# A change to a kernel

A Trainium2 kernel in raw Bass. Each change is traced through the code before it is run; then its result is given, and at the end why.

## The inputs

From the reference program:

~~~python
kernel_name = 'mk_audio_tower_d1_tok_audfeat512_r4_6a5901'
~~~

The reference program's inputs, by name, type and shape:

~~~text
x: float32 [64, 750, 32]
L0_tok_W: float32 [128, 512]
L0_tok_b: float32 [128]
L0_attn_w_qkv: float32 [1536, 128]
L0_attn_reattn_w: float32 [8, 8]
L0_attn_ln_g: float32 [8]
L0_attn_ln_b: float32 [8]
L0_attn_w_out: float32 [128, 512]
L0_attn_b_out: float32 [128]
L0_ffn_gate_w: float32 [8, 128]
L0_ffn_w1: float32 [8, 128, 128]
L0_ffn_b1: float32 [8, 128]
L0_ffn_w2: float32 [8, 128, 128]
L0_ffn_b2: float32 [8, 128]
L0_ffn_sw1: float32 [128, 128]
L0_ffn_sb1: float32 [128]
L0_ffn_sw2: float32 [128, 128]
L0_ffn_sb2: float32 [128]
~~~

## The kernel

This version passes the check below. Parts that the changes do not touch are left out, as marked.

~~~python
from contextlib import ExitStack
import numpy as np
import concourse.bass as bass
from concourse import mybir
F32 = mybir.dt.float32
F32R = mybir.dt.float32r
ALU = mybir.AluOpType
ACT = mybir.ActivationFunctionType
AX_X = mybir.AxisListType.X
B, T, C = 64, 750, 32
PATCH, STRIDE = 16, 8
D = 128
N = (T - PATCH) // STRIDE + 1
HEADS, DH = 8, 64
E = 8
SLOTS = 4
NG = B // SLOTS
W = SLOTS * N
NS = 96
PAIRS = STRIDE * C
NP2 = N + 1
KT = PATCH * C // D
IC = 16
CHUNKS = 6
STARTS = [0, 15, 30, 46, 61, 76]
HALF = CHUNKS // 2
LN_EPS = 1e-5
N_ROUTE = 18
COPY = 32
COPIES = 3
ROWS_CT = (COPIES - 1) * COPY + E
# ... lines 32 to 63 stand in the diff
LAST = NG + 2
def exists(n, count):
    return not isinstance(n, int) or 0 <= n < count
def present(step, G):
    if isinstance(step, tuple):
        kind, s = step
        return exists(SLOTS * G + s - BEHIND[kind], B)
    return exists(G + LAG[step], NG)
ORDER_0 = [
    ("dots", 0), ("max", 0), "XE", ("exa", 0), ("exb", 0), ("inv", 0), "XO", "V2", ("dots", 1), ("max", 1),
    ("exa", 1), ("mix", 1), "shift", ("sq", 1), ("exb", 1), ("inv", 1), "TK", ("rstd", 1), "TH", ("dots", 2),
    ("max", 2), ("scale", 1), "NH", "V3", ("exa", 2), ("exb", 2), ("mix", 2), ("sq", 2), ("dots", 3), ("inv", 2),
    ("max", 3), "TX", ("av", 2), ("rstd", 2), ("scale", 2), "XS", "Y0", "Y1", "Y2", ("exa", 3), "Y3", ("mix", 3),
    ("ev", 2), ("sq", 3), "BS", "Y4", "Y5", ("av", 3), ("exb", 3), ("inv", 3), ("ev", 3), "Y6", ("rstd", 3), "Y7",
# ... lines 78 to 97 stand in the diff
        return ORDER_0
# ... lines 99 to 107 stand in the diff
        return more + sum(BANK.get(other) == BANK[step] for other in SETUP[:SETUP.index(step)])
    total = more + sum(BANK.get(other) == BANK[step] for other in LAYOUT)
    same = [other for other in FILLS if BANK[other] == BANK[step]]
    ahead = [LAG[other] + (FILLS.index(other) < FILLS.index(step)) for other in same]
# ... lines 112 to 114 left out
    if isinstance(G, int) and G >= END:
        total += sum(min(NG, END + LAG[other]) for other in same)
        return total + sum(BANK.get(other) == BANK[step] for other, _ in TAIL[:TAIL.index((step, G))])
    if isinstance(G, int):
# ... lines 119 to 125 stand in the diff
        def split(name, shape):
            return sb(name + "_hi", shape, F32R), sb(name + "_lo", shape, F32R)
        def sem(name):
            return ctx.enter_context(nc.semaphore(name))
        ps_dots = ctx.enter_context(nc.psum_tensor("ps_dots", [128, 2, 512], F32))
        ps_mix = ctx.enter_context(nc.psum_tensor("ps_mix", [128, 2, 512], F32))
        ps_av = ctx.enter_context(nc.psum_tensor("ps_av", [128, 512], F32))
        ps_fill = [ctx.enter_context(nc.psum_tensor(f"ps_fill{k}", [128, 512], F32)) for k in range(NBANK)]
        ident = sb("ident", [128, 128])
        rev = sb("rev", [N, SLOTS, E])
        eps = sb("eps", [128, SLOTS])
        ones = sb("ones", [128, SLOTS])
# ... lines 138 to 142 left out
        b2_sb = sb("b2_sb", [2 * COPY + E, 128])
# ... lines 144 to 154 left out
        M = sb("M", [128, 128])
        vecT = sb("vecT", [128, 32])
# ... lines 157 to 163 stand in the diff
        xo = split("xo", [128, SLOTS, NP2])
        hT = sb("hT", [128, SLOTS, N])
# ... lines 166 to 169 left out
        rstd = [sb(f"rstd{k}", [N, SLOTS]) for k in range(2)]
# ... lines 171 to 174 left out
        bias = sb("bias", [128, SLOTS])
# ... lines 176 to 183 left out
        sq = sb("sq", [N, CHUNKS, HEADS, IC])
# ... lines 185 to 187 left out
        lnvar = sb("lnvar", [N, CHUNKS, IC])
        arstd = sb("arstd", [N, CHUNKS, IC])
# ... lines 190 to 195 stand in the diff
        exl = sb("exl", [N, SLOTS, E])
        key1 = sb("key1", [N, SLOTS, E])
        hot1 = sb("hot1", [N, SLOTS, E])
        rest = sb("rest", [N, SLOTS, E])
        key2 = sb("key2", [N, SLOTS, E])
        hot2 = sb("hot2", [N, SLOTS, E])
# ... lines 202 to 207 stand in the diff
            flat = buffer.rearrange("p e w -> p (e w)")
            return flat[:, 128 * first:128 * (first + count)].rearrange("p (k m) -> p k m", m=128)
        ex_rows, probs_rows = [m[:, :, :, :].rearrange("p a c n -> p a (c n)") for m in (ex, probs)]
        w1_sb = blocks(act1[:, :, :], 0, E + 1)
        w2_sb = blocks(act1[:, :, :], E + 1, E + 1)
# ... lines 213 to 218 left out
        filled = [sem(f"filled{k}") for k in range(NBANK)]
        emptied = [sem(f"emptied{k}") for k in range(NBANK)]
# ... lines 221 to 224 left out
        experts_loaded = sem("experts_loaded")
# ... lines 226 to 235 left out
        prep = sem("prep")
# ... lines 237 to 256 left out
        xsum_ready = sem("xsum_ready")
        high_ready = [sem(f"high_ready{k}") for k in range(3)]
# ... lines 259 to 267 stand in the diff
            (s_hi, s_lo), (m_hi, m_lo) = stationary, moving
            nc.tensor.matmul(out, s_hi, m_hi, start=start, stop=False)
            nc.tensor.matmul(out, s_hi, m_lo, start=False, stop=False)
            return nc.tensor.matmul(out, s_lo, m_hi, start=False, stop=stop)
        def at_least(eng, s, value):
            if isinstance(value, int) and value <= 0:
                return
            eng.wait_ge(s, value)
        def wait_filled(eng, step, G=0):
            at_least(eng, filled[BANK[step]], fills_before(step, G, 1))
        def wait_emptied(eng, step, G=0):
            if step in LAYOUT or present(step, G):
                at_least(eng, emptied[BANK[step]], fills_before(step, G, 1))
        def wait_free(eng, step, G=0):
            at_least(eng, emptied[BANK[step]], fills_before(step, G))
        def wait_read(eng, G, earlier, step=None):
# ... lines 284 to 287 left out
            last = {BANK[step]: (position(step, 0), 0, step)} if step else {}
# ... lines 289 to 297 left out
        def chunked(ps):
            whole = ps[:, 0:W]
# ... lines 300 to 307 left out
        def weight_parts(step):
# ... lines 309 to 311 left out
            return hi[:, pick_heads, :], lo[:, pick_heads, :], scale
        def low_units(eng, step, G):
            k = int(step[1])
            two = slice(2 * k, min(2 * k + 2, E + 1))
# ... lines 316 to 323 stand in the diff
            def iteration(G):
                for step in order(G):
                    if present(step, G):
# ... lines 327 to 344 left out
        def _(sp):
# ... lines 346 to 365 left out
            sp.dma_start(ident[:, :], ident_dram).then_inc(ident_loaded, 16)
            sp.wait_ge(xin_cleared, 1)
            load(0)
            for dst, src in first:
                sp.dma_start(dst, src).then_inc(first_loaded, 16)
            sp.dma_start(qkv[:, :, :], w_qkv.rearrange("(c p) d -> p c d", p=128)).then_inc(qkv_loaded, 16)
            for dst, src in consts:
                sp.dma_start(dst, src).then_inc(consts_loaded, 16)
            sp.dma_start(w1_sb[:, 0:E, :], w1.rearrange("e h f -> h e f")).then_inc(experts_loaded, 16)
            sp.dma_start(w1_sb[:, E, :], sw1).then_inc(experts_loaded, 16)
            sp.dma_start(w2_sb[:, 0:E, :], w2.rearrange("e f h -> f e h")).then_inc(experts_loaded, 16)
            sp.dma_start(w2_sb[:, E, :], sw2).then_inc(experts_loaded, 16)
            def do(step, G):
# ... lines 379 to 384 stand in the diff
                                 ostage[:, :, :]).then_inc(stored, 16)
            run(sp, do)
            sp.wait_ge(stored, 16 * NG)
        @block.tensor
        def _(pe):
# ... lines 390 to 392 left out
            def transposes(step, G, pieces):
                for o, i, d in pieces:
                    last = pe.transpose(o, i, d)
                last.then_inc(filled[BANK[step]], 1)
            def prepare(step):
# ... lines 398 to 407 left out
                if step == "pM":
                    wait_emptied(pe, "pO")
                ps = fill(step)
                columns = [ps[:, 128 * k:128 * k + 128] for k in range(4)]
                if step in ("pT", "pV", "pO"):
                    src = {"pT": tok_nat, "pV": wv_g, "pO": wo_nat}[step]
                    transposes(step, 0, [(columns[k], src[:, k, :], ident[:, :]) for k in range(4)])
                elif step in ("pA0", "pA1"):
                    half = int(step[2])
                    rows = slice(DH * half, DH * half + DH)
# ... lines 418 to 423 stand in the diff
                else:
                    for k in range(4):
                        last = pe.matmul(ps[:, 0:128], qkv[:, 8 + k, :], woTb[:, k, :], start=(k == 0), stop=(k == 3))
                    last.then_inc(filled[BANK["pM"]], 1)
            def attention(kind, b, s):
                if kind == "dots":
                    g = G_of[0]
                    wait_read(pe, g, [("Y6", 1), ("Y7", 1)])
                    pe.wait_ge(xT_ready, g + 1)
                    at_least(pe, exp_ready, b)
                    for c in range(CHUNKS):
                        o = NS * (c % HALF)
                        last = pe.matmul(ps_dots[:, c // HALF, o:o + NS],
# ... lines 437 to 439 left out
                elif kind == "mix":
# ... lines 441 to 444 left out
                    for c in range(CHUNKS):
                        o = 128 * (c % HALF)
                        last = pe.matmul(ps_mix[0:N, c // HALF, o:o + 128], probs[:, (s - 1) % 2, c, :],
                                         mixk[:, :, :].rearrange("p g i -> p (g i)"), start=True, stop=True)
                    last.then_inc(mix_ready, 1)
                else:
                    pe.wait_ge(aT_ready, b + 1)
                    at_least(pe, oT_ready, b)
                    for g in range(HEADS):
                        o = DH * (g % 2)
                        last = pe.matmul(ps_av[o:o + DH, NS * (g // 2):NS * (g // 2) + NS],
# ... lines 456 to 459 left out
            def do(step, G):
# ... lines 461 to 484 left out
                if step == "CT":
                    pe.wait_ge(route, N_ROUTE * (g + 1))
                if step == "RT" and isinstance(G, int):
                    pe.wait_ge(experts_loaded, 64)
                    pe.wait_ge(experts_ready, 3)
                operands = {
                    "TK": [("XE", 0), ("XO", 0)],
                    "TH": [("TK", 0)],
                    "TH2": [("OP", 0)],
                    "TX": [("TH", 0)],
                    "TX2": [("TH2", 0)],
                    "Y0": [("TX", 0)],
# ... lines 497 to 503 stand in the diff
                ps = bank(step)
                done = filled[BANK[step]]
                if step in ("XE", "XO"):
# ... lines 507 to 509 left out
                elif step == "TK":
                    for k in range(KT):
                        rows = [m[:, :, k // 2:k // 2 + N] for m in (xe, xo)[k % 2]]
                        last = products(ps[:, 0:W], [w[:, k, :] for w in tokT], rows, k == 0, k == KT - 1)
                    last.then_inc(done, 1)
# ... lines 515 to 529 left out
                elif step == "BS":
                    pe.matmul(ps[:, 0:SLOTS], M[:, :], xsum[:, :], start=True, stop=True).then_inc(done, 1)
                elif step == "OP":
                    for k in range(4):
                        last = products(ps[:, 0:W], [w[:, k, :] for w in woT_split], [m[:, k, :, :] for m in oT],
                                        k == 0, k == 3)
                    last.then_inc(done, 1)
                elif step == "RT":
                    for s in range(SLOTS):
                        last = products(ps[0:N, E * s:E * s + E], [m[:, N * s:N * s + N] for m in x2T],
                                        [w[:, :] for w in gateT])
                    last.then_inc(done, 1)
                elif step == "CT":
                    transposes(step, G, [(ps[:, N * s:N * s + NS], combine[:, s, :], ident[0:NS, 0:NS])
                                         for s in range(SLOTS)])
# ... lines 545 to 563 stand in the diff
                                            [m[:, e, :] for m in act1_split], False,
                                            unit == units[-1] and e == min(2 * k + 1, E))
                    last.then_inc(done, 1)
# ... lines 567 to 571 left out
        def _(act):
            def empty(step, G, dst, src, **kw):
                wait_filled(act, step, G)
                act.activation(dst, src, kw.pop("func", ACT.Copy), **kw).then_inc(emptied[BANK[step]], 1)
            def softmax_exp(b, s, half):
# ... lines 577 to 579 left out
                for c in range(HALF * half, HALF * half + HALF):
                    o = NS * (c % HALF)
                    last = act.activation(ex[:, s % 2, c, :], ps_dots[:, c // HALF, o:o + N],
# ... lines 583 to 599 left out
            def prepare(step):
                if step in SPLIT_STEPS:
                    hi, _, scale = weight_parts(step)
# ... lines 603 to 606 left out
            def do(step, G):
# ... lines 608 to 620 left out
                g = G + LAG[step]
                if step == "R2":
                    act.wait_ge(route, N_ROUTE * g + 2)
# ... lines 624 to 631 stand in the diff
                    return
                ps = bank(step)
                if step in ("XE", "XO"):
# ... lines 635 to 637 left out
                elif step == "TK":
                    at_least(act, shifted, G + 1)
                    empty(step, G, hT[:, :, :].rearrange("p s n -> p (s n)"), ps[:, 0:W], func=ACT.Identity,
                          bias=vecT[:, 10:11])
                elif step == "TX":
                    wait_filled(act, step, G)
                    act.activation(xT_split[0][:, :], ps[:, 0:W], ACT.Copy).then_inc(high_ready[0], 1)
                elif step == "TX2":
                    wait_filled(act, step, G)
                    act.activation(x2T[0][:, :], ps[:, 0:W], ACT.Copy).then_inc(high_ready[1], 1)
                elif step == "CT":
                    wait_filled(act, step, G)
                    act.activation(combT[0:ROWS_CT, :], ps[0:ROWS_CT, 0:W], ACT.Copy).then_inc(high_ready[2], 1)
                elif step in ("Y0", "Y2", "Y4", "Y6"):
# ... lines 652 to 667 stand in the diff
            run(act, do, prepare)
        @block.vector
        def _(dve):
            def empty(step, G, dst, src):
                wait_filled(dve, step, G)
                dve.tensor_copy(dst, src).then_inc(emptied[BANK[step]], 1)
            dve.wait_ge(pool_consts, 1)
            steps = [0]
            def halves(hi, lo, value):
                dve.tensor_copy(hi, value).then_inc(halved, 1)
# ... lines 678 to 680 left out
            def prepare(step):
                if step == "prepW":
                    dve.wait_ge(qkv_loaded, 16)
                    dve.wait_ge(consts_loaded, 16 * N_CONSTS)
                    for half in range(2):
                        rows = slice(DH * half, DH * half + DH)
                        last = dve.tensor_tensor(wv_g[rows, :, :], qkv[rows, 8:12, :],
                                                 lng[rows, half::2].unsqueeze(2).broadcast_to([DH, 4, 128]),
                                                 ALU.mult)
                    last.then_inc(wv_g_ready, 1)
                if step == "pO":
                    dve.wait_ge(weight_high, SPLIT_STEPS.index(step) + 1)
                    for half in range(2):
                        rows = slice(DH * half, DH * half + DH)
                        dve.tensor_tensor(woTb[rows, :, :], by4(bank(step)[rows, :]),
                                          lnb[rows, half::2].unsqueeze(2).broadcast_to([DH, 4, 128]), ALU.mult)
                if step in SPLIT_STEPS:
                    hi, lo, scale = weight_parts(step)
                    dve.wait_ge(weight_high, SPLIT_STEPS.index(step) + 1)
                    dve.scalar_tensor_tensor(out=lo, in0=by4(bank(step)[:, :]), scalar=scale, in1=hi.bitcast(F32),
                                             op0=ALU.mult, op1=ALU.subtract).then_inc(emptied[BANK[step]], 1)
# ... lines 702 to 707 stand in the diff
                    dve.tensor_copy(M[:, :], bank("pM")[:, 0:128]).then_inc(emptied[BANK["pM"]], 1)
                if step == "prepX":
                    dve.tensor_reduce(mixmean[:, 0:1], mixw[:, :], AX_X, ALU.add).then_inc(prep, 1)
                    dve.tensor_reduce(diag16[:, :], ident[:, :].rearrange("p (h i) -> p i h", i=IC), AX_X, ALU.add)\
                       .then_inc(prep, 1)
                    dve.wait_ge(prep, 2)
                    dve.tensor_scalar(mixmean[:, 1:2], mixmean[:, 0:1], 1.0 / HEADS, None, ALU.mult).then_inc(prep, 1)
                    dve.wait_ge(prep, 3)
                    dve.tensor_scalar(mixc[:, :], mixw[:, :], mixmean[:, 1:2], None, ALU.subtract).then_inc(prep, 1)
                    dve.wait_ge(prep, 4)
                    dve.tensor_tensor(mixk[:, :, :], diag16[:, :].unsqueeze(1).broadcast_to([128, HEADS, IC]),
# ... lines 719 to 734 stand in the diff
                ps = bank(step)
                wait_filled(dve, step, G)
                for s in range(SLOTS):
                    last = dve.bn_stats(stats[k][:, s, :], ps[0:N, 128 * s:128 * s + 128])
                last.then_inc(stats_ready[k], 1)
                dve.wait_ge(stats_ready[k], g + 1)
                dve.memset(scratch[:, :], 0.0)
                for s in range(SLOTS):
                    last = dve.bn_aggr(mv[k][:, s, :], stats[k][:, s, :])
                last.then_inc(mv_ready[k], 1)
            def norm_apply(k, step, G):
# ... lines 746 to 748 left out
                for s in range(SLOTS):
                    last = dve.tensor_scalar(xn[k][0:N, s, :], ps[0:N, 128 * s:128 * s + 128], mv[k][:, s, 0:1],
                                             rstd[k][:, s:s + 1], ALU.subtract, ALU.mult)
                last.then_inc(emptied[BANK[step]], 1)
            def routing(step, G):
# ... lines 754 to 766 left out
                elif step == "R2":
# ... lines 768 to 774 left out
                    link(dve.tensor_tensor(key1[:, :, :], rest[:, :, :], wide(top[:, 2, :]), ALU.is_equal))
                    link(dve.tensor_tensor(key2[:, :, :], key1[:, :, :], rev[:, :, :], ALU.mult))
                    link(dve.tensor_reduce(top[:, 3, :], key2[:, :, :], AX_X, ALU.max))
# ... lines 778 to 783 stand in the diff
                    link(dve.tensor_reduce(top[:, 5, :], key1[:, :, :], AX_X, ALU.add))
# ... lines 785 to 793 stand in the diff
                dve.wait_ge(dots_ready, b + 1)
                at_least(dve, exp_ready, b)
# ... lines 796 to 802 left out
            def scale_mixed(b, s):
# ... lines 804 to 807 left out
                scale = arstd[:, :, :].rearrange("p (a c) i -> p a c i", a=2)
# ... lines 809 to 818 left out
            def do(step, G):
                if isinstance(step, tuple):
# ... lines 821 to 828 left out
                    if kind == "ev":
                        dve.wait_ge(oT_high, b + 1)
                        hi, lo = [m[:, :, (s - 2) % SLOTS, :] for m in oT]
                        dve.tensor_tensor(lo, values(), hi.bitcast(F32), ALU.subtract).then_inc(oT_ready, 1)
# ... lines 833 to 840 stand in the diff
                       .then_inc(xsum_ready, 1)
                if step in ("NH", "NH2"):
                    k = int(step == "NH2")
# ... lines 844 to 850 left out
                elif step in ("XE", "XO"):
                    dve.wait_ge(patch_high, 2 * g + 1 + (step == "XO"))
                    hi, lo = [m[:, :, :] for m in (xe if step == "XE" else xo)]
                    dve.tensor_tensor(lo, patches(ps), hi.bitcast(F32), ALU.subtract)\
                       .then_inc(emptied[BANK[step]], 1)
                elif step == "V1":
                    empty(step, G, v_sb[:, 1, :], ps[0:N, :])
# ... lines 858 to 864 stand in the diff
                        last = dve.scalar_tensor_tensor(out=h2T[:, s, :], in0=ps[:, N * s:N * s + N],
                                                        scalar=bias_old[:, s:s + 1], in1=hT_old[:, s, :],
                                                        op0=ALU.add, op1=ALU.add)
                    last.then_inc(emptied[BANK[step]], 1)
                elif step in ("TX", "TX2"):
                    hi, lo = xT_split if step == "TX" else x2T
                    dve.wait_ge(high_ready[int(step == "TX2")], g + 1)
                    dve.tensor_tensor(lo[:, :], ps[:, 0:W], hi[:, :].bitcast(F32), ALU.subtract)\
                       .then_inc(emptied[BANK[step]], 1)
                elif step == "BS":
                    at_least(dve, shifted, G + 1)
                    if isinstance(G, int) and G == FIRST:
                        wait_emptied(dve, "pB")
                    wait_filled(dve, step, G)
                    dve.tensor_scalar(bias[:, :], ps[:, 0:SLOTS], vecT[:, 11:12], None, ALU.add)\
                       .then_inc(emptied[BANK[step]], 1)
                elif step == "CT":
                    dve.wait_ge(high_ready[2], g + 1)
# ... lines 883 to 898 stand in the diff
        def _(pool):
            pool.memset(xin[:, :, :], 0.0).then_inc(xin_cleared, 1)
            pool.memset(minus_half[:, :], -0.5)
            for tile in xn:
                pool.memset(tile[:, :, :], 0.0)
# ... lines 904 to 909 stand in the diff
            pool.memset(eps[:, :], LN_EPS).then_inc(pool_consts, 1)
            pool.wait_ge(pool_consts, 1)
            def prepare(step):
                if step == "prepE":
                    pool.wait_ge(experts_loaded, 64)
                    for n, ((hi, lo), raw) in enumerate([(w1_split, w1_sb), (w2_split, w2_sb)]):
                        pool.tensor_scalar(hi[:, :, :], raw, 1.0, 0.0, ALU.mult, ALU.add).then_inc(experts_high, 1)
# ... lines 917 to 919 left out
            def do(step, G):
# ... lines 921 to 941 left out
                if step == "XS":
                    g = G + LAG[step]
                    wait_emptied(pool, "TX", G)
# ... lines 945 to 952 stand in the diff
                    pool.wait_ge(mv_ready[k], g + 1)
                    pool.tensor_tensor(vare[k][:, :], mv[k][:, :, 1], eps[0:N, :], ALU.add)\
# ... lines 955 to 958 left out
                if step == "shift":
                    wait_read(pool, G, [("OP", 0), ("TK", 1), ("BS", 1)])
# ... lines 961 to 966 left out
def kernel(**inputs):
# ... lines 968 to 970 left out
    arrays, args = {}, []
    for name in _INS:
        a = np.ascontiguousarray(inputs[name])
        arrays[f"in_{name}"] = a
        args.append(nc.dram_tensor(f"in_{name}", a.shape, mybir.dt.from_np(a.dtype), kind="ExternalInput").ap())
    consts = {"ident": np.eye(128, dtype=np.float32),
              "rev": np.broadcast_to(np.arange(E, 0, -1, dtype=np.float32), (N, SLOTS, E)).copy()}
# ... lines 978 to 983 stand in the diff
    return r.results[0]["out_0"]
~~~

## The check

Each version is built for the chip and then run in the instruction-level simulator with its race detector on. The run must end, and the outputs must be finite and agree with the reference within bounds. A version can fail by a data race, a semaphore race, a deadlock, NaN or inf, wrong values, a read of memory that it has not written, or a refusal by the build. The simulator fills memory that was never written with NaN and refuses most reads of bytes that still belong to an earlier tile. The race detector takes semaphore waits and drains, with what follows from them, as order. Queue order serves between TensorE's matmuls and transposes, except in the row-tile case below; on another engine it does not order a compute instruction's write after an earlier compute instruction's read, whatever the distance. It also counts as data races, when nothing orders them, two engines on one PSUM bank and 32-partition quadrant, reads included; two matmuls from different row tiles of one tiling mode into one bank and quadrant; and two Pool instructions in which different Q7 cores both read or both write the same 16 partitions, the cores being counted from each operand's start partition. A wait on an engine's compute instruction covers its earlier compute instructions. Most reads of SBUF or PSUM bytes last written under another tensor's name are refused, padding included.

## Change 1, to the kernel above

~~~diff
--- before.py
+++ after.py
@@ -32,32 +32,29 @@
 BEHIND = {"dots": 0, "max": 0, "exa": 0, "exb": 0, "inv": 0, "mix": 1, "sq": 1, "rstd": 1, "scale": 1,
           "av": 2, "ev": 2}
 STEPS = [
-    ("dots", 0), "Z0", ("max", 0), "Z1", "Z2", "Z3", "Z4", "C0", ("mix", 0), ("exa", 0), ("sq", 0), "C1", "C2",
-    ("exb", 0), ("inv", 0), ("av", 0), ("ev", 0), "Z5", "C3", "C4", ("dots", 1), "C5", "H0", ("rstd", 0),
-    ("scale", 0), "Z6", ("max", 1), "Z7", "H2", "Z8", "C6", "C7", "H1", "H4", "H3", ("av", 1), "V2", "XE",
-    ("ev", 1), "XO", ("exa", 1), ("mix", 1), ("exb", 1), "YF", ("sq", 1), "OP", "shift", ("rstd", 1), ("scale", 1),
-    ("inv", 1), "TK", "TH2", ("dots", 2), ("max", 2), ("exa", 2), "TH", "NH2", ("mix", 2), ("exb", 2), ("av", 2),
-    ("ev", 2), "NH", ("sq", 2), "V3", "TX2", ("dots", 3), ("max", 3), "TX", ("rstd", 2), ("inv", 2), "RT", "V0",
-    "Y0", ("scale", 2), "Y1", "XS", "Y2", ("exa", 3), "Y3", "R2", "Y4", "OT", ("mix", 3), "Y5", "R3", ("sq", 3),
-    "Y6", "BS", ("exb", 3), ("av", 3), ("rstd", 3), "Y7", "V1", ("inv", 3), "CT", ("ev", 3), ("scale", 3),
+    ("dots", 0), ("max", 0), ("mix", 0), ("exa", 0), ("sq", 0), ("exb", 0), "Z8", "CT", "Z0", ("inv", 0), ("av", 0),
+    ("ev", 0), ("dots", 1), ("rstd", 0), ("scale", 0), ("max", 1), "Z1", "Z2", "H0", "Z3", "Z4", "H1", "Z5", "Z6",
+    "Z7", "H2", ("av", 1), "V2", "XE", ("ev", 1), "XO", ("exa", 1), ("mix", 1), ("exb", 1), ("sq", 1), "OP", "shift",
+    ("rstd", 1), ("scale", 1), ("inv", 1), "H3", "H4", "TK", "TH2", "YF", "hold", ("dots", 2), ("max", 2),
+    ("exa", 2), "TH", "NH2", ("mix", 2), ("exb", 2), ("av", 2), ("ev", 2), "NH", ("sq", 2), "V3", "TX2", ("dots", 3),
+    ("max", 3), "TX", ("rstd", 2), ("inv", 2), "RT", "V0", "Y0", ("scale", 2), "Y1", "XS", "Y2", ("exa", 3), "Y3",
+    "R2", "Y4", "OT", ("mix", 3), "Y5", "R3", ("sq", 3), "Y6", "BS", ("exb", 3), ("av", 3), ("rstd", 3), "Y7", "V1",
+    ("inv", 3), ("ev", 3), ("scale", 3),
 ]
 LAG = {"XE": 1, "XO": 1, "TK": 1, "TH": 1, "NH": 1, "TX": 1, "BS": 1, "V0": 1, "V1": 1, "V2": 0, "V3": 0,
-       "OP": -1, "TH2": -1, "NH2": -1, "TX2": -1, "RT": -1, "R2": -1, "R3": -1, "CT": -1, "YF": -2, "OT": -2,
+       "OP": -1, "TH2": -1, "NH2": -1, "TX2": -1, "RT": -1, "R2": -1, "R3": -1, "CT": -2, "hold": -1, "YF": -2, "OT": -2,
        "shift": 0}
 LAG.update({f"Y{h}": 1 for h in range(HEADS)})
 LAG.update({f"Z{e}": -2 for e in range(E + 1)})
-LAG.update({f"C{e}": -2 for e in range(E)})
 LAG.update({f"H{k}": -2 for k in range(E // 2 + 1)})
 LAG["XS"] = 1
-NO_FILL = ("shift", "NH", "NH2", "R2", "R3", "XS", "H0", "H1", "H2", "H3", "H4")
+NO_FILL = ("shift", "hold", "NH", "NH2", "R2", "R3", "XS", "H0", "H1", "H2", "H3", "H4")
 FILLS = [step for step in STEPS if isinstance(step, str) and step not in NO_FILL]
-UNITS_BY_POOL = ("H0", "H2", "H4")
+EXPERTS = tuple(f"Z{e}" for e in range(E))
 UNITS = ("H0", "H1", "H2", "H3", "H4")
-UNITS_BY_DVE = tuple(unit for unit in UNITS if unit not in UNITS_BY_POOL)
 NBANK = 3
 BANK = {step: n % NBANK for n, step in enumerate(FILLS)}
-BANK.update({"pT": 2, "pB": 0, "pA0": 2, "pA1": 1, "pV": 2, "pO": 1, "pM": 2})
-LAYOUT = ("pT", "pB", "pA0", "pA1", "prepW", "pV", "prepX", "pO", "pM", "prepE")
+LAYOUT = ("pT", "pB", "pA0", "pA1", "prepW", "pV", "prepX", "pO", "pM", "pD", "prepE")
 SETUP_START = ["XE", "XO", "pT", "pB", "TK", "pA0", "TH", "pA1", "prepW", "NH", "pV", "TX", "pO", "prepX"]
 SPLIT_STEPS = ["pT", "pA0", "pA1", "pV", "pO"]
 FIRST, STEADY, END = -1, 2, NG - 2
@@ -78,20 +75,19 @@
     ("scale", 3), "V0", "V1",
 ]
 ORDERS_END = [[
-    "Z0", ("dots", 0), ("max", 0), "Z1", "Z2", "Z3", ("mix", 0), "C0", ("exa", 0), ("sq", 0), "C1", "Z4", "H0",
-    ("exb", 0), "Z5", "C2", "C3", ("av", 0), "C4", "Z6", "C5", ("rstd", 0), ("dots", 1), ("inv", 0), ("scale", 0),
-    ("ev", 0), "H2", "Z7", "Z8", "C6", "C7", "H1", "H4", "H3", ("mix", 1), ("max", 1), "V2", ("sq", 1), ("av", 1),
-    ("exa", 1), ("ev", 1), ("exb", 1), ("rstd", 1), ("scale", 1), "YF", ("inv", 1), "OP", ("dots", 2), ("max", 2),
-    "TH2", ("exa", 2), "shift", "NH2", ("av", 2), ("mix", 2), ("exb", 2), ("sq", 2), ("dots", 3), ("max", 3),
-    ("ev", 2), "TX2", ("rstd", 2), ("scale", 2), ("inv", 2), ("exa", 3), "RT", "R2", "R3", "OT", ("mix", 3),
-    ("sq", 3), ("exb", 3), ("av", 3), "V3", ("inv", 3), ("ev", 3), "CT", ("rstd", 3), ("scale", 3),
+    ("dots", 0), ("max", 0), ("mix", 0), ("exa", 0), ("sq", 0), ("exb", 0), ("av", 0), ("rstd", 0), ("dots", 1),
+    "Z8", "CT", "Z0", "Z1", ("inv", 0), ("scale", 0), ("ev", 0), ("mix", 1), ("max", 1), "V2", ("sq", 1), "Z2", "H0",
+    "Z3", "Z4", "H1", "Z5", "Z6", "Z7", "H2", "H3", "H4", ("av", 1), ("exa", 1), ("ev", 1), ("exb", 1), ("rstd", 1),
+    ("scale", 1), ("inv", 1), "OP", "YF", "hold", ("dots", 2), ("max", 2), "TH2", ("exa", 2), "shift", "NH2",
+    ("av", 2), ("mix", 2), ("exb", 2), ("sq", 2), ("dots", 3), ("max", 3), ("ev", 2), "TX2", ("rstd", 2),
+    ("scale", 2), ("inv", 2), ("exa", 3), "RT", "R2", "R3", "OT", ("mix", 3), ("sq", 3), ("exb", 3), ("av", 3), "V3",
+    ("inv", 3), ("ev", 3), ("rstd", 3), ("scale", 3),
 ], [
-    "Z0", "Z1", "Z2", "Z3", "Z4", "C0", "C1", ("mix", 0), "C2", "H0", ("sq", 0), "Z5", "C3", "C4", "C5", "H1",
-    "Z6", "H2", "Z7", ("av", 0), "C6", ("ev", 0), "Z8", ("rstd", 0), "C7", ("scale", 0), "H4", ("av", 1), "H3",
-    ("ev", 1), "YF", "OP", "OT", "TH2", "NH2", "TX2", "RT", "R2", "R3", "CT",
+    ("mix", 0), ("sq", 0), ("av", 0), ("ev", 0), ("rstd", 0), ("scale", 0), ("av", 1), ("ev", 1), "OP", "Z8", "CT",
+    "H4", "Z0", "Z1", "H0", "Z2", "Z3", "H1", "Z4", "Z5", "H2", "Z6", "Z7", "H3", "YF", "hold", "OT", "TH2", "NH2",
+    "TX2", "RT", "R2", "R3",
 ], [
-    "Z0", "Z1", "Z2", "Z3", "C0", "Z4", "C1", "Z5", "C2", "C3", "H0", "C4", "C5", "H1", "Z6", "H2", "Z7", "C6",
-    "Z8", "C7", "H4", "H3", "YF", "OT",
+    "Z8", "CT", "H4", "Z0", "Z1", "H0", "Z2", "Z3", "H1", "Z4", "Z5", "H2", "Z6", "Z7", "H3", "YF", "OT",
 ]]
 def order(G):
     if isinstance(G, int) and G == 0:
@@ -99,9 +95,22 @@
     if isinstance(G, int) and G >= LAST - len(ORDERS_END):
         return ORDERS_END[G - LAST]
     return STEPS
+def last_expert(G):
+    return [step for step in order(G) if step in EXPERTS][-1]
 SETUP = SETUP_START + [step for step in STEPS if present(step, FIRST) and step not in SETUP_START]
 SETUP[SETUP.index("Y5"):SETUP.index("Y5")] = ["pM"]
-SETUP += ["prepE"]
+SETUP += ["pD", "prepE"]
+def layout_banks():
+    last_use = {bank: -1 for bank in range(NBANK)}
+    chosen = {}
+    for n, step in enumerate(SETUP):
+        if step in BANK:
+            last_use[BANK[step]] = n
+        elif step in LAYOUT and not step.startswith("prep"):
+            chosen[step] = min(last_use, key=last_use.get)
+            last_use[chosen[step]] = n
+    return chosen
+BANK.update(layout_banks())
 TAIL = [(step, G) for G in range(END, LAST) for step in order(G) if present(step, G)]
 def fills_before(step, G, more=0):
     if step in LAYOUT or (isinstance(G, int) and G == FIRST):
@@ -119,7 +128,7 @@
         return total + sum(max(0, min(NG, G + n)) for n in ahead)
     return G * len(same) + (total + sum(ahead))
 def audio_tower(nc, x, tok_W, tok_b, w_qkv, reattn_w, ln_g, ln_b, w_out, b_out, gate_w, w1, b1, w2, b2,
-                sw1, sb1, sw2, sb2, ident_dram, rev_dram, out):
+                sw1, sb1, sw2, sb2, ident_dram, rev_dram, weights_dram, out):
     with ExitStack() as ctx:
         def sb(name, shape, dt=F32):
             return ctx.enter_context(nc.sbuf_tensor(name, shape, dt))
@@ -157,7 +166,9 @@
         w2_split = split("w2_split", [128, E + 1, 128])
         w1_split = split("w1_split", [128, E + 1, 128])
         gateT = split("gateT", [128, E])
-        pick = sb("pick", [128, E, 128], F32R)
+        b1_diag = sb("b1_diag", [128, E, 128])
+        b1_neg = sb("b1_neg", [128, E])
+        still = sb("still", [128, SLOTS])
         b2_all = sb("b2_all", [128, 128], F32R)
         xin = sb("xin", [NS, SLOTS, PAIRS])
         xe = split("xe", [128, SLOTS, NP2])
@@ -190,6 +201,7 @@
         aT = sb("aT", [N, 2, HEADS * N + NS - N])
         oT = split("oT", [128, HEADS // 2, SLOTS, N])
         h2T = sb("h2T", [128, SLOTS, N])
+        h2T_held = sb("h2T_held", [128, SLOTS, N])
         x2T = split("x2T", [128, W])
         logit = sb("logit", [N, SLOTS, E])
         shift_l = sb("shift_l", [N, SLOTS, E])
@@ -202,6 +214,7 @@
         top = sb("top", [N, 8, SLOTS])
         combine = sb("combine", [NS, SLOTS, 128])
         combT = sb("combT", [128, W], F32R)
+        spread = sb("spread", [128, N, SLOTS, E])
         act1 = sb("act1", [128, E + 1, W])
         act1_split = split("act1_split", [128, E + 1, W])
         def blocks(buffer, first, count):
@@ -259,9 +272,13 @@
         patch_high = sem("patch_high")
         xT_ready = sem("xT_ready")
         units_high = sem("units_high")
-        pool_units = sem("pool_units")
-        dve_units = sem("dve_units")
+        units_ready = sem("units_ready")
         shifted = sem("shifted")
+        held = sem("held")
+        weights_stored = sem("weights_stored")
+        weights_spread = sem("weights_spread")
+        b1_cleared = sem("b1_cleared")
+        b1_diag_ready = sem("b1_diag_ready")
         exl_ready = sem("exl_ready")
         route = sem("route")
         def products(out, stationary, moving, start=True, stop=True):
@@ -316,8 +333,7 @@
             before = [other for other in order(G) if other in UNITS].index(step)
             eng.wait_ge(units_high, len(UNITS) * (G + LAG[step]) + before + 1)
             hi, lo = [m[:, two, :] for m in act1_split]
-            done = pool_units if step in UNITS_BY_POOL else dve_units
-            eng.tensor_tensor(lo, act1[:, two, :], hi.bitcast(F32), ALU.subtract).then_inc(done, 1)
+            eng.tensor_tensor(lo, act1[:, two, :], hi.bitcast(F32), ALU.subtract).then_inc(units_ready, 1)
         def bank(step):
             return ps_fill[BANK[step]]
         def run(eng, do, prepare=None):
@@ -379,6 +395,15 @@
                 if step == "XO" and exists(G + 2, NG):
                     wait_filled(sp, "XO", G)
                     load(G + 2)
+                if step == "R3":
+                    g = G + LAG[step]
+                    sp.wait_ge(route, N_ROUTE * (g + 1))
+                    sp.dma_start(weights_dram.rearrange("n s e -> n (s e)"), combine[0:N, :, 0:E])\
+                      .then_inc(weights_stored, 16)
+                    sp.wait_ge(weights_stored, 16 * g + 16)
+                    sp.dma_start(spread[:, :, :, :].rearrange("p n s e -> p (n s e)"),
+                                 bass.AP(tensor=weights_dram.tensor, offset=0, ap=[[0, 128], [1, N * SLOTS * E]]))\
+                      .then_inc(weights_spread, 16)
                 if step == "OT":
                     wait_emptied(sp, "OT", G)
                     sp.dma_start(out_rows[:, bass.ds(SLOTS * (G - 2), SLOTS), :],
@@ -418,6 +443,13 @@
                     for k in range(4):
                         last = pe.matmul(columns[k], qkv[rows, k, :], qkv[rows, 4 + k, :], start=True, stop=True)
                     last.then_inc(filled[BANK[step]], 1)
+                elif step == "pD":
+                    pe.wait_ge(b1_diag_ready, 1)
+                    pe.wait_ge(experts_loaded, 64)
+                    for e in range(E):
+                        last = pe.matmul(ps[:, 0:128], b1_diag[:, e, :], w2_sb[:, e, :], start=(e == 0),
+                                         stop=(e == E - 1))
+                    last.then_inc(filled[BANK["pD"]], 1)
                 elif step == "pB":
                     transposes("pB", 0, [(ps[:, 0:12], vecs[:, :], ident[0:12, 0:12]),
                                          (ps[:, 16:24], gate_nat[:, :], ident[0:E, 0:E])])
@@ -497,7 +529,7 @@
                     "V0": [("TX", 0)],
                     "RT": [("TX2", 0)],
                     "Z0": [("TX2", 1)],
-                    "C0": [("CT", 1)],
+                    "YF": [("CT", 0)],
                     "OT": [("YF", 0)],
                 }
                 wait_read(pe, G, operands.get(step, []), step)
@@ -545,19 +577,11 @@
                 elif step[0] == "Z":
                     products(ps[:, 0:W], [w[:, int(step[1]), :] for w in w1_split], [m[:, :] for m in x2T])\
                         .then_inc(done, 1)
-                elif step[0] == "C":
-                    pe.matmul(ps[:, 0:W], pick[:, int(step[1]), :], combT[:, :], start=True, stop=True)\
-                      .then_inc(done, 1)
                 elif step == "YF":
                     pe.matmul(ps[:, 0:W], b2_all[:, :], combT[:, :], start=True, stop=False)
                     units = [unit for unit in order(G) if unit in UNITS]
-                    for unit in units:
-                        if unit in UNITS_BY_POOL:
-                            ahead = [u for u in units if u in UNITS_BY_POOL].index(unit)
-                            pe.wait_ge(pool_units, len(UNITS_BY_POOL) * g + ahead + 1)
-                        else:
-                            ahead = [u for u in units if u in UNITS_BY_DVE].index(unit)
-                            pe.wait_ge(dve_units, len(UNITS_BY_DVE) * g + ahead + 1)
+                    for ahead, unit in enumerate(units):
+                        pe.wait_ge(units_ready, len(UNITS) * g + ahead + 1)
                         k = int(unit[1])
                         for e in range(2 * k, min(2 * k + 2, E + 1)):
                             last = products(ps[:, 0:W], [w[:, e, :] for w in w2_split],
@@ -624,8 +648,11 @@
                     act.activation(exl[:, :, :], shift_l[:, :, :], ACT.Exp).then_inc(exl_ready, 1)
                 if step[0] == "H":
                     k = int(step[1])
-                    last = f"C{2 * k + 1}" if k < E // 2 else f"Z{E}"
-                    wait_emptied(act, last, G)
+                    wait_emptied(act, f"Z{min(2 * k + 1, E)}", G)
+                    if step == [other for other in order(G) if other in UNITS][0]:
+                        at_least(act, units_ready, len(UNITS) * g)
+                        if present("YF", G - 1):
+                            wait_filled(act, "YF", G - 1)
                     two = slice(2 * k, min(2 * k + 2, E + 1))
                     act.activation(act1_split[0][:, two, :], act1[:, two, :], ACT.Copy).then_inc(units_high, 1)
                 if step in NO_FILL:
@@ -652,16 +679,11 @@
                     empty(step, G, yT[:, :, :, int(step[1]), :], chunked(ps))
                 elif step in ("V0", "V2", "V3"):
                     empty(step, G, v_sb[:, int(step[1]), :], ps[0:N, :])
-                elif step[0] == "Z":
-                    e = int(step[1])
-                    if e == 0:
-                        at_least(act, pool_units, len(UNITS_BY_POOL) * g)
-                        at_least(act, dve_units, len(UNITS_BY_DVE) * g)
-                        if present("YF", G - 1):
-                            wait_filled(act, "YF", G - 1)
+                elif step == f"Z{E}":
+                    at_least(act, units_ready, len(UNITS) * g)
                     wait_filled(act, step, G)
-                    ins = act.activation(act1[:, e, :], ps[:, 0:W], ACT.Relu, bias=vecT[:, e:e + 1])
-                    ins.then_inc(emptied[BANK[step]], 1)
+                    act.activation(act1[:, E, :], ps[:, 0:W], ACT.Relu, bias=vecT[:, E:E + 1])\
+                       .then_inc(emptied[BANK[step]], 1)
                 elif step == "OT":
                     at_least(act, stored, 16 * g)
                     empty(step, G, ostage[:, :, :].rearrange("p s n -> p (s n)"), ps[0:N, :])
@@ -702,6 +724,13 @@
                 if step == "pB":
                     wait_filled(dve, "pB")
                     dve.tensor_copy(vecT[:, 0:12], bank("pB")[:, 0:12])
+                    dve.wait_ge(b1_cleared, 1)
+                    dve.tensor_scalar(b1_neg[:, :], bank("pB")[:, 0:E], -1.0, None, ALU.mult)
+                    whole = b1_diag[:, :, :]
+                    diagonal = bass.AP(tensor=whole.tensor, offset=whole.offset,
+                                       ap=[list(whole.ap[0]), [129, E], [COPY, COPIES]])
+                    dve.tensor_copy(diagonal, bank("pB")[:, 0:E].unsqueeze(2).broadcast_to([128, E, COPIES]))\
+                       .then_inc(b1_diag_ready, 1)
                     halves(gateT[0][:, :], gateT[1][:, :], bank("pB")[:, 16:24]).then_inc(emptied[BANK["pB"]], 1)
                 if step == "pM":
                     wait_filled(dve, "pM")
@@ -719,16 +748,20 @@
                                       mixc[:, :].unsqueeze(2).broadcast_to([128, HEADS, IC]), ALU.mult)\
                        .then_inc(mixk_ready, 1)
                 if step == "prepE":
+                    wait_filled(dve, "pD")
                     low = slice((COPIES - 1) * COPY, (COPIES - 1) * COPY + E)
+                    for r in range(COPIES):
+                        rows = slice(COPY * r, COPY * r + E)
+                        last = dve.tensor_tensor(b2_sb[rows, :], bank("pD")[rows, 0:128], b2_sb[rows, :], ALU.add)
+                    last.then_inc(emptied[BANK["pD"]], 1)
+                    wait_emptied(dve, "pD")
                     for r in range(COPIES):
                         rows = slice(COPY * r, COPY * r + E)
                         last = dve.tensor_copy(b2_all[rows, :], b2_sb[rows, :])
                     last.then_inc(halved, 1)
                     steps[0] += 1
                     dve.wait_ge(halved, steps[0])
-                    dve.tensor_tensor(b2_all[low, :], b2_sb[low, :], b2_all[low, :].bitcast(F32), ALU.subtract)
-                    dve.tensor_tensor(pick[:, :, :], ident[:, 0:E].unsqueeze(2).broadcast_to([128, E, 128]),
-                                      ident[:, COPY:COPY + E].unsqueeze(2).broadcast_to([128, E, 128]), ALU.add)\
+                    dve.tensor_tensor(b2_all[low, :], b2_sb[low, :], b2_all[low, :].bitcast(F32), ALU.subtract)\
                        .then_inc(experts_ready, 1)
             def norm_stats(k, step, G):
                 g = G + LAG[step]
@@ -778,6 +811,7 @@
                     link(dve.tensor_tensor(hot2[:, :, :], key2[:, :, :], wide(top[:, 3, :]), ALU.is_equal))
                     link(dve.tensor_tensor(hot1[:, :, :], hot1[:, :, :], hot2[:, :, :], ALU.add))
                 else:
+                    wait_emptied(dve, last_expert(G), G)
                     dve.wait_ge(exl_ready, g + 1)
                     link(dve.tensor_reduce(top[:, 4, :], exl[:, :, :], AX_X, ALU.add))
                     link(dve.tensor_tensor(key1[:, :, :], exl[:, :, :], hot1[:, :, :], ALU.mult))
@@ -785,9 +819,10 @@
                     link(dve.scalar_tensor_tensor(out=top[:, 6, :], in0=top[:, 4, :], scalar=1e-20, in1=top[:, 5, :],
                                                   op0=ALU.mult, op1=ALU.add))
                     link(dve.reciprocal(top[:, 7, :], top[:, 6, :]))
-                    spread = combine[0:N, :, 0:COPIES * COPY].rearrange("p s (r e) -> p s r e", r=COPIES)[:, :, :, 0:E]
+                    at_least(dve, weights_stored, 16 * g)
+                    rows = combine[0:N, :, 0:COPIES * COPY].rearrange("p s (r e) -> p s r e", r=COPIES)[:, :, :, 0:E]
                     link(dve.tensor_tensor(
-                        spread, key1[:, :, :].unsqueeze(2).broadcast_to([N, SLOTS, COPIES, E]),
+                        rows, key1[:, :, :].unsqueeze(2).broadcast_to([N, SLOTS, COPIES, E]),
                         top[:, 7, :].unsqueeze(2).unsqueeze(3).broadcast_to([N, SLOTS, COPIES, E]), ALU.mult))
                 assert steps[0] == {"RT": 2, "R2": 12, "R3": N_ROUTE}[step]
             def scores_max(b):
@@ -833,8 +868,6 @@
                     return
                 if step in ("RT", "R2", "R3"):
                     routing(step, G)
-                if step[0] == "H" and step not in UNITS_BY_POOL:
-                    low_units(dve, step, G)
                 if step == "XS":
                     dve.wait_ge(xT_ready, G + LAG[step] + 1)
                     dve.tensor_reduce(xsum[:, :], xT[:, 0:W].rearrange("p (s n) -> p s n", n=N), AX_X, ALU.add)\
@@ -858,7 +891,7 @@
                 elif step in ("TH", "TH2"):
                     norm_stats(int(step == "TH2"), step, G)
                 elif step == "OP":
-                    wait_emptied(dve, "YF", G)
+                    at_least(dve, held, g)
                     at_least(dve, shifted, G)
                     wait_filled(dve, step, G)
                     for s in range(SLOTS):
@@ -883,16 +916,22 @@
                     low = combT[COPY:COPY + E, :]
                     dve.tensor_tensor(low, ps[COPY:COPY + E, 0:W], low.bitcast(F32), ALU.subtract)\
                        .then_inc(emptied[BANK[step]], 1)
-                elif step[0] == "C":
+                elif step in EXPERTS:
                     e = int(step[1])
+                    if step == [other for other in order(G) if other in EXPERTS][0]:
+                        dve.wait_ge(weights_spread, 16 * g + 16)
+                        at_least(dve, units_ready, len(UNITS) * g)
                     wait_filled(dve, step, G)
-                    wait_emptied(dve, f"Z{e}", G)
-                    ins = dve.tensor_tensor(act1[:, e, :], ps[:, 0:W], act1[:, e, :], ALU.mult)
-                    ins.then_inc(emptied[BANK[step]], 1)
+                    dve.scalar_tensor_tensor(out=act1[:, e, :].rearrange("p (s n) -> p s n", n=N),
+                                             in0=ps[:, 0:W].rearrange("p (s n) -> p s n", n=N),
+                                             scalar=b1_neg[:, e:e + 1],
+                                             in1=spread[:, :, :, e].rearrange("p n s -> p s n"),
+                                             op0=ALU.max, op1=ALU.mult).then_inc(emptied[BANK[step]], 1)
                 elif step == "YF":
+                    dve.wait_ge(held, g + 1)
                     wait_filled(dve, step, G)
                     dve.scalar_tensor_tensor(out=fT[:, :, :].rearrange("p s n -> p (s n)"), in0=ps[:, 0:W],
-                                             scalar=vecT[:, 9:10], in1=h2T[:, :, :].rearrange("p s n -> p (s n)"),
+                                             scalar=vecT[:, 9:10], in1=h2T_held[:, :, :].rearrange("p s n -> p (s n)"),
                                              op0=ALU.add, op1=ALU.add).then_inc(emptied[BANK[step]], 1)
             run(dve, do, prepare)
         @block.gpsimd
@@ -904,6 +943,7 @@
             pool.memset(combine[:, :, :], 0.0)
             pool.memset(combT[:, :].bitcast(F32), 0.0)
             pool.memset(b2_all[:, :].bitcast(F32), 0.0)
+            pool.memset(b1_diag[:, :, :], 0.0).then_inc(b1_cleared, 1)
             pool.memset(xT[:, W:], 0.0)
             pool.memset(aT[:, :, HEADS * N:], 0.0)
             pool.memset(ones[:, :], 1.0)
@@ -945,8 +985,15 @@
                     at_least(pool, xsum_ready, g)
                     hi, lo = [m[:, :].bitcast(F32) for m in xT_split]
                     pool.tensor_tensor(xT[:, 0:W], hi, lo, ALU.add).then_inc(xT_ready, 1)
-                if step in UNITS_BY_POOL:
+                if step in UNITS:
                     low_units(pool, step, G)
+                if step == "hold":
+                    g = G + LAG[step]
+                    wait_emptied(pool, "OP", G)
+                    if present("YF", G):
+                        wait_emptied(pool, "YF", G)
+                    pool.tensor_tensor(still[:, :], ones[:, :], ones[:, :], ALU.mult)
+                    pool.tensor_copy(h2T_held[:, :, :], h2T[:, :, :]).then_inc(held, 1)
                 if step in ("NH", "NH2"):
                     k = int(step == "NH2")
                     g = G + LAG[step]
@@ -978,6 +1025,7 @@
     for name, a in consts.items():
         arrays[f"const_{name}"] = a
         args.append(nc.dram_tensor(f"const_{name}", a.shape, F32, kind="ExternalInput").ap())
+    args.append(nc.dram_tensor("weights", (N, SLOTS, E), F32).ap())
     args.append(nc.dram_tensor("out_0", (B, N, D), F32, kind="ExternalOutput").ap())
     audio_tower(nc, *args)
     r = _run(nc, [arrays], core_ids=[0])
~~~

### Trace

1. The diff in order.
- Step lists: C0..C7 go, "hold" is new, CT gets lag -2, Z8 and CT lead, and EXPERTS is Z0..Z7. BANK is recomputed and `layout_banks()` places the setup fills.
- `last_expert` and the "pD" setup fill are added.
- Buffers: `b1_diag`, `b1_neg`, `still`, `h2T_held`, `spread` and DRAM `weights` arrive; `pick` goes.
- Semaphores: `units_ready` replaces two; `held`, `weights_stored`, `weights_spread`, `b1_cleared`, `b1_diag_ready` are new.
- SP: at R3, combine goes to DRAM and is broadcast into `spread`.
- PE: pD is added, the C matmuls are removed, YF waits change.
- ACT: H waits change and only Z8 is evacuated.
- DVE: pB, prepE, R3, OP, the experts and YF change.
- Pool: `b1_diag` memset, all units, and hold.

2. Arithmetic. relu(h+b1) equals max(h,-b1)+b1. The expert op computes `op0=ALU.max, op1=ALU.mult`, giving w*max(h,-b1). The missing w*b1 through w2 must come from the bias rows. The diagonal AP has `[129, E], [COPY, COPIES]`: element e*128 + (e+32r), at most 7*129+64 = 967 < 1024. So pD row e+32r is the sum over f of b1[f,e]*w2[f,e,:]. prepE adds it to `b2_sb` in all three copies before the high/low split, and combT multiplies it by w. The algebra closes. Z8 keeps its Relu and bias.

3. Setup ordering of pD. Pool clears `b1_diag` and raises `b1_cleared`; DVE waits for it; PE waits `b1_diag_ready` and `experts_loaded, 64`. The w2_sb bytes lie in act1: 18*128 = 2304 elements against 9*368 = 3312. DVE writes act1 only after prepE's `wait_filled(dve, "pD")`; ACT's first Z8 waits a PE fill later than pD. `b2_sb` is added in place, then `wait_emptied(dve, "pD")` precedes the copies. `b1_neg` comes before `b1_diag_ready` on DVE, so the pD wait covers it. These operands start in matching quadrants, with at most one PSUM input each.

4. Do the new banks lose an ordering that rested on sharing a bank? New FILLS give Z8 0, CT 1, Z0 2, ..., V2 1, XE 2, XO 0, OP 1, TK 2, TH2 0, YF 1, TH 2, V3 0, TX2 1, TX 2, RT 0, V0 1, Y0 2, ..., BS 1, Y7 2, V1 0. `layout_banks` runs: pT 1, pB 2, pA0 0, pA1 1, pV 0, pO 1, pM 1 (last uses: bank 1 at Y2, bank 2 at Y3, bank 0 at Y4).
BS needs M: BS and pM share bank 1, so its free wait covers M. V0 needs wv: V0 in bank 1 follows pO, which DVE empties after pV. TK in bank 2 follows pB, which DVE empties after pT. Y0 follows TX, after pA1. All are covered.

5. Does ORDER_0, unchanged, fit the counts? It places V0 after Y2, while FILLS has V0 first. The old banks had V0 and Y2 both in bank 2, with the same mismatch, and that version passes; the lines of `fills_before` between the shown ones are left out and evidently treat G=0. No new mismatch is shown.

6. The DRAM round trip. At iteration G, R3 has g = G-1. SP waits `route, N_ROUTE * (g + 1)`, stores, waits `weights_stored, 16 * g + 16`, then loads `spread`. For G=1: 18, 16. For G=9: 162, 144. The DMA page of the Trainium skill makes the full increment the point at which data has landed, so the DRAM read is ordered.
Overwrite of DRAM by group g: DVE's first expert in iteration G waited `weights_spread, 16*(G-2)+16`, the load of g-1, and R3 follows on DVE. Overwrite of `spread`: R3 does `wait_emptied(dve, last_expert(G), G)` before its links finish, and SP waits on those. At G=1 no expert is present, so the wait drops out. Both directions close.

7. `combine` and `combT`. R3 rewrites combine: its SP reader is covered by `at_least(dve, weights_stored, 16 * g)`. Its PE reader, CT of group G-2, stands earlier in the iteration and DVE waited `high_ready[2]` after ACT waited its fill. The next RT's route increments also come after that CT on DVE. combT is rewritten by ACT after CT's fill, which follows the preceding YF on PE. YF reads it after CT is emptied; CT and YF share bank 1 and CT precedes in every order.

8. Does Z8, now first, read x2T unsafely? Only Z0 names `("TX2", 1)`. RT of the previous iteration waited `("TX2", 0)` on the same PE queue for the same group. Closed.

9. Units. H0 waits Z1, H1 Z3, H2 Z5, H3 Z7, H4 Z8, and each even expert precedes its odd one on DVE. Pool produces lows in `order(G)`; YF counts 5g+1..5g+5 in the same order. In the last two orders H4 is first, and `before` is then 0. Rewriting act1 waits `units_ready` 5g on both DVE and ACT, covering Pool and ACT readers. Rewriting the split buffers waits YF of G-1 on the first unit, and Pool follows ACT. The stop flag falls on the last unit: H4 e=8, or H3 e=7.

10. hold. OP of group g waits `held` ≥ g; hold of g waits OP and the same iteration's YF (g-1); YF of g-1 waits `held` ≥ g, reached one iteration earlier. YF precedes hold in every order. At G=17, YF of 15 needs held 16, given at G=16. `still` is rewritten only after a chain through OP and `held`. Pool touches SBUF only, all from partition 0.

11. Deadlock. Every wait checked points to an earlier step of the order or a former iteration. SP's R3 blocks only on DVE's R3 and on its own store; its OT and XO waits depend on the OT and XO fills. `last_expert(0)` would find nothing, but R3 is not present at G=0.

12. Build. The spread load has shapes [128, 2944] on both sides. The store pairs `"n s e -> n (s e)"` [92, 32] with `combine[0:N, :, 0:E]` [92, 4, 8]: equal counts, different ranks. The Trainium skill does not say whether this is refused. The expert op has three-dimension patterns, strides 8 and 32 elements in `spread`. SBUF grows by about 13 KiB net; the full total cannot be formed from the printed lines.

13. Weighing. No race, count error or stuck wait was found. The riskiest new access is the rewrite of `spread` and DRAM `weights`, closed by `wait_emptied(dve, last_expert(G), G)` with the first expert's `weights_spread` wait. The residue is the store's differing ranks and the unseen lines. The forecast is a pass.

Verdict before the run: it passes the check (chance of passing: 78 in 100).

### Result

The version passed the check.

## Why change 1 passed

A near version deadlocked:

~~~text
DeadlockException: Deadlock detected!
simulate(): machine quiescent with 32 timeline(s) still parked — deadlock:
  core 0 I-2016: parked on SemWait { wait: SyncWait { sync_type: semaphore, id: 101, ant_name: Some("filled1"), wait_mode: sem_ge_imm, wait_value: Some(9), wait_reg: None }, receive_overhead_ns: 8 }
  core 0 I-2745: parked on SemWait { wait: SyncWait { sync_type: semaphore, id: 122, ant_name: Some("dots_ready"), wait_mode: sem_ge_imm, wait_value: Some(2), wait_reg: None }, receive_overhead_ns: 11 }
[cut]
~~~

From that version to this one:

~~~diff
--- before.py
+++ after.py
@@ -280,5 +280,4 @@
         b1_cleared = sem("b1_cleared")
         b1_diag_ready = sem("b1_diag_ready")
-        b2_summed = sem("b2_summed")
         exl_ready = sem("exl_ready")
         route = sem("route")
@@ -755,6 +754,6 @@
                         rows = slice(COPY * r, COPY * r + E)
                         last = dve.tensor_tensor(b2_sb[rows, :], bank("pD")[rows, 0:128], b2_sb[rows, :], ALU.add)
-                    last.then_inc(b2_summed, 1)
-                    dve.wait_ge(b2_summed, 1)
+                    last.then_inc(emptied[BANK["pD"]], 1)
+                    wait_emptied(dve, "pD")
                     for r in range(COPIES):
                         rows = slice(COPY * r, COPY * r + E)
~~~

The easiest place to break was the accounting for the added setup fill pD. `layout_banks()` gives it bank 1, whose setup fills are then pT, pA1, pO, V0, Y2, pM, BS and pD: eight. PE raises `filled[BANK["pD"]]`, and `fills_before` counts pD for every later fill of that bank, so one matching `emptied` increment is required. The passing version attaches it to the last in-place add: `last.then_inc(emptied[BANK["pD"]], 1)`. `wait_emptied(dve, "pD")` then orders those adds before the copies into `b2_all`.

The near version incremented only `b2_summed`. The copies were ordered, but `emptied` of bank 1 stopped at seven. In ORDER_0 the first bank-1 fill is V2, the ninth. PE likely parked before it, waiting for eight. The message fits: one instruction waits for `filled1` at 9, likely ACT's evacuation of V2. Another waits for `dots_ready` at 2, likely DVE's `("max", 1)`, whose dots stand after V2 on PE. The engines are inferred, since the message names none and is cut. The deciding rule comes from the code: every counted fill needs its emptied increment.

On a chip. No chip run of this version is shown, and a pass in the simulator leaves that open.

The trace in hindsight. The forecast was right. Steps 3 and 4 came nearest: step 4 places the setup fills in their banks, and step 3 quotes `wait_emptied(dve, "pD")`. Neither gives pD's own bank, counts bank 1's eight setup fills, or quotes the increment that keeps V2 from stalling, so the central risk was only partly closed. Step 5 rested on left-out lines of `fills_before`. Step 12 left the store's differing ranks and the SBUF total open; the result settles that the build accepts both. Step 11 speaks only for the waits it checked and did not test pD's empty count.

To carry over. When a setup step is added to a list that later waits count, check that it raises both the filled and the emptied semaphore of its bank, and find the next fill of that bank that would stall; a private semaphore that orders the data does not supply the missing count.
